# A change to a kernel

A Trainium2 kernel in raw Bass. Each change is traced through the code before it is run; then its result is given, and at the end why.

## The inputs

From the reference program:

~~~python
kernel_name = 'mk_cond_seq_d4_seqx_r4_98c09a'
~~~

The reference program's inputs, by name, type and shape:

~~~text
x: float32 [2, 1024, 256]
cond_1024: float32 [2, 256]
L0_cond_attention_weights: float32 [256, 16]
L0_cond_temperature: float32 [1, 1, 16]
L0_cond_values: float32 [256, 16, 64]
L0_cond_operator: float32 [1024, 256]
L0_cond_ff1: float32 [512, 256]
L0_cond_ff1_bias: float32 [1, 1, 256]
L0_cond_ff2: float32 [256, 256]
L0_cond_ff2_bias: float32 [1, 1, 256]
L0_cond_ln_gamma: float32 [256]
L0_cond_ln_beta: float32 [256]
L1_cond_norm1_w: float32 [256]
L1_cond_film1_w: float32 [256, 512]
L1_cond_film1_b: float32 [512]
L1_cond_q_w: float32 [256, 256]
L1_cond_q_b: float32 [256]
L1_cond_k_w: float32 [256, 256]
L1_cond_k_b: float32 [256]
L1_cond_v_w: float32 [256, 256]
L1_cond_v_b: float32 [256]
L1_cond_proj_w: float32 [256, 256]
L1_cond_proj_b: float32 [256]
L1_cond_norm2_w: float32 [256]
L1_cond_film2_w: float32 [256, 512]
L1_cond_film2_b: float32 [512]
L1_cond_mlp_w1: float32 [256, 1024]
L1_cond_mlp_b1: float32 [1024]
L1_cond_mlp_w2: float32 [1024, 256]
L1_cond_mlp_b2: float32 [256]
L2_cond_ln_g: float32 [256]
L2_cond_ln_b: float32 [256]
L2_cond_Wg: float32 [256, 256]
L2_cond_bg: float32 [256]
L2_cond_Wb: float32 [256, 256]
L2_cond_bb: float32 [256]
L2_cond_Wqkv: float32 [768, 256]
L2_cond_bqkv: float32 [768]
L2_cond_Wp: float32 [256, 256]
L2_cond_bp: float32 [256]
L2_cond_W1: float32 [1024, 256]
L2_cond_b1: float32 [1024]
L2_cond_W2: float32 [256, 1024]
L2_cond_b2: float32 [256]
L3_cond_W_ada: float32 [256, 256]
L3_cond_b_ada: float32 [256]
L3_cond_ln1_g: float32 [256]
L3_cond_ln1_b: float32 [256]
L3_cond_Wqkv: float32 [3072, 256]
L3_cond_qn_g: float32 [64]
L3_cond_qn_b: float32 [64]
L3_cond_kn_g: float32 [64]
L3_cond_kn_b: float32 [64]
L3_cond_Wout: float32 [256, 1024]
L3_cond_mlp_g: float32 [256]
L3_cond_mlp_b: float32 [256]
L3_cond_Wgate: float32 [8, 256]
L3_cond_fc1s: float32 [8, 1024, 256]
L3_cond_b1s: float32 [8, 1024]
L3_cond_fc2s: float32 [8, 256, 1024]
L3_cond_b2s: float32 [8, 256]
~~~

## The kernel

This version passes the check below. Parts that the changes do not touch are left out, as marked.

~~~python
from contextlib import ExitStack
import concourse.bass as bass
from concourse import mybir
F32 = mybir.dt.float32
BF16 = mybir.dt.bfloat16
F32R = mybir.dt.float32r
U32 = mybir.dt.uint32
ALU = mybir.AluOpType
ACT = mybir.ActivationFunctionType
AX = mybir.AxisListType
P = 128
B, S, D = 2, 1024, 256
# ... lines 13 to 17 left out
TC = C // P
# ... lines 19 to 85 left out
class Film:
# ... lines 87 to 111 left out
    def dve_gains(self, dve):
# ... lines 113 to 119 left out
        for i in range(2):
            for k in range(KF):
                dve.tensor_scalar(g["gain"][:, i, k, :], raw[:, i, k, :], 1.0, nw[i][:, k:k + 1],
                                  ALU.add, ALU.mult).then_inc(self.made, 1)
                dve.tensor_copy(g["shift"][:, i, k, :], raw[:, i, KF + k, :]).then_inc(self.made, 1)
# ... lines 125 to 266 left out
def layer0(nc, sems, g, w, w1, w2, w3):
    EPS_ATT, EPS_LN = 1e-30, 1e-6
    FT = H * 64 // P
    with Stage(nc, sems, "l0") as s:
# ... lines 271 to 304 left out
        (wload, awl, atts, attmax, attexp, attr, sel_m, selr, cum, rbs, cvs, rbc, ats, ops, opc, f1s, f1c, f2s,
         f2d, ch, lnd, pl, dens, los, stats, rstds, rload, whi, vlo, olo, chi, clo, ahi, alo, ohi, gained, shifted) = [s.sem(n) for n in (
             "weights", "aw", "att_scores", "att_max", "att_exp", "att_rows", "sel_made", "sel_rounded", "cumsum",
             "rb_sum", "cv_sum", "rb_copied", "at_made", "op_sum", "op_copied", "ff1_sum", "ff1_copied",
             "ff2_sum", "ff2_added", "dve_step", "normed", "pool_step", "weights_times_count", "weights_lo", "stats",
# ... lines 310 to 331 left out
        def _(pool):
# ... lines 333 to 355 left out
            def finish(c):
                for t in range(c * TC, (c + 1) * TC):
                    pool.wait_ge(lnd, t + 1)
                    pool.tensor_tensor(X[:, t, :], X[:, t, :], gam[:, :], ALU.mult).then_inc(gained, 1)
                    pool.wait_ge(gained, t + 1)
                    pool.tensor_tensor(X[:, t, :], X[:, t, :], bet[:, :], ALU.add).then_inc(shifted, 1)
# ... lines 362 to 364 left out
            for c in range(NC):
# ... lines 366 to 388 left out
                if c >= 1:
                    finish(c - 1)
            finish(NC - 1)
        @block.scalar
        def _(act):
# ... lines 394 to 423 left out
            for c in range(NC):
# ... lines 425 to 446 left out
                act.wait_ge(stats, c + 1)
# ... lines 448 to 535 left out
        def _(dve):
# ... lines 537 to 583 left out
            for c in range(NC):
# ... lines 585 to 623 left out
                dve.reciprocal(rstd[:, ts], rstd[:, ts]).then_inc(stats, 1)
# ... lines 625 to 628 left out
class NormTurn:
    def __init__(self, s, X, gain, shift, ident, banks, eps, mean=True, bufs=2, name="norm"):
        self.X, self.gain, self.shift, self.ident, self.banks = X, gain, shift, ident, banks
# ... lines 632 to 659 left out
    def act_root(self, act, c):
        act.wait_ge(self.inverse, c + 1)
        ts = slice(c * TC, (c + 1) * TC)
        act.activation(self.rstd[:, ts], self.rstd[:, ts], ACT.Sqrt).then_inc(self.root, 1)
    def dve_norm(self, dve, c):
        dve.wait_ge(self.root, c + 1)
        if c >= 2:
            dve.wait_ge(self.turned, (c - 1) * KF)
        for t in range(TC):
            tt = c * TC + t
            slot = self.xn[:, (c % 2) * TC + t, :]
            if self.mean:
                ins = dve.tensor_scalar(slot, self.X[:, tt, :], self.mv[:, tt, 0:1], self.rstd[:, tt:tt + 1],
                                        ALU.subtract, ALU.mult)
            else:
                ins = dve.tensor_scalar(slot, self.X[:, tt, :], self.rstd[:, tt:tt + 1], None, ALU.mult)
        ins.then_inc(self.normed, 1)
# ... lines 677 to 685 left out
    def act_scale(self, act, c):
        b = c * C // S
        for kf in range(KF):
            act.wait_ge(self.turned, c * KF + kf + 1)
            act.activation(self.out[:, c % self.bufs, kf, :], self.banks[kf][:, :], ACT.Identity,
                           bias=self.shift[:, kf, b:b + 1], scale=self.gain[:, kf, b:b + 1]).then_inc(self.ready, 1)
    def dve_start(self, dve):
        for c in range(2):
            self.dve_stats(dve, c)
            self.dve_norm(dve, c)
    def dve_next(self, dve, c):
        if c + 2 < NC:
            self.dve_norm(dve, c + 2)
        if c + 3 < NC:
            self.dve_stats(dve, c + 3)
    def act_start(self, act):
        self.act_root(act, 0)
        self.act_root(act, 1)
        self.act_scale(act, 0)
    def act_next(self, act, c):
        if c + 1 < NC:
            self.act_scale(act, c + 1)
        if c + 2 < NC:
            self.act_root(act, c + 2)
# ... lines 710 to 716 left out
def layer1_qkv(nc, sems, g, w, w2):
    with Stage(nc, sems, "l1qkv") as s:
# ... lines 719 to 724 left out
        nt = NormTurn(s, g["X"], g["gain"][:, 0], g["shift"][:, 0], g["ident"], bank[0:2], 1e-6, mean=False)
        kept, loaded, scaled, qks, qkc, vs, vc, qkh, qkl, vh, vl = (s.sem(n) for n in (
# ... lines 727 to 745 left out
        def _(act):
            nt.act_start(act)
            act.wait_ge(loaded, 96)
            act.activation(bqs[:, :], bq[:, :], ACT.Copy, scale=SC).then_inc(scaled, 1)
            act.wait_ge(scaled, 1)
# ... lines 751 to 764 left out
        def _(pe):
            nt.pe_turn(pe, 0)
            pe.wait_ge(loaded, 96)
            for c in range(NC):
# ... lines 769 to 779 left out
                for t in range(TC):
                    if c >= 1 and t % 2 == 0:
                        pe.wait_ge(vc, (c - 1) * TC + t + 2)
# ... lines 783 to 789 left out
        def _(dve):
# ... lines 791 to 793 left out
            def values(c):
# ... lines 795 to 797 left out
                for t in range(TC):
# ... lines 799 to 801 left out
                    dve.tensor_tensor(vf[:, t, :], bank[6 + t // 2][:, (t % 2) * D:(t % 2 + 1) * D],
                                      bv[:, :], ALU.add).then_inc(vc, 1)
                for t in range(TC):
                    dve.wait_ge(vc, c * TC + t + 1)
# ... lines 806 to 821 left out
def layer1_attention(nc, sems, g, w):
    with Stage(nc, sems, "l1att") as s:
# ... lines 824 to 848 left out
        def _(pe):
            use = [0]
            def turn(t):
                pe.wait_ge(exps, t + 1)
                for half in range(2):
                    if use[0] >= 2:
                        pe.wait_ge(emptied, use[0] - 1)
                    for i in range(TC):
                        mm = pe.transpose(ring[use[0] % 2][:, i * P:(i + 1) * P],
                                          prob[:, t % 2, (half * TC + i) * P:(half * TC + i + 1) * P], ident[:, :])
                    mm.then_inc(filled, 1)
                    use[0] += 1
# ... lines 861 to 884 left out
            for t in range(T + 1):
# ... lines 886 to 896 left out
                if t >= 1:
                    turn(t - 1)
# ... lines 899 to 902 left out
        def _(dve):
# ... lines 904 to 910 left out
            def residual(gr):
                if gr == 0:
                    dve.wait_ge(xbs, T)
                for half in range(2):
                    dve.wait_ge(filled, use[0] + 1)
                    for i in range(2):
                        t = gr * TC + half * 2 + i
                        ins = dve.scalar_tensor_tensor(X[:, t, :], ring[use[0] % 2][:, i * D:(i + 1) * D],
                                                       inv[:, t:t + 1], X[:, t, :], ALU.mult, ALU.add)
                    ins.then_inc(emptied, 1)
                    use[0] += 1
            for t in range(T + 1):
# ... lines 923 to 925 left out
                if t >= 1:
                    empty(t - 1)
                    if t % TC == 0:
# ... lines 929 to 932 left out
                        residual(gr)
# ... lines 934 to 959 left out
def layer1_mlp(nc, sems, g, w):
    F = 4 * D // P
    with Stage(nc, sems, "l1mlp") as s:
# ... lines 963 to 972 left out
        nt = NormTurn(s, X, g["gain"][:, 1], g["shift"][:, 1], g["ident"], bank[0:2], 1e-6, mean=False)
# ... lines 974 to 1003 left out
        def _(act):
# ... lines 1005 to 1009 left out
            nt.act_root(act, 0)
            high(range(2))
            nt.act_root(act, 1)
            nt.act_scale(act, 0)
            high(range(2, 4))
            for c in range(2, NC):
                nt.act_root(act, c)
# ... lines 1017 to 1065 left out
        def _(dve):
# ... lines 1067 to 1077 left out
            def residual(c):
                for t in range(c * TC, (c + 1) * TC):
                    dve.wait_ge(xbs, t + 1)
                    dve.wait_ge(downs, t // 2 + 1)
                    dve.tensor_tensor(X[:, t, :], bank[6 + t % TC // 2][:, (t % 2) * D:(t % 2 + 1) * D], xb[:, t, :],
                                      ALU.add).then_inc(downc, 1)
# ... lines 1084 to 1086 left out
            for c in range(NC):
                for j in range(F):
# ... lines 1089 to 1095 left out
                    if j == 4 and c + 2 < NC:
                        nt.dve_norm(dve, c + 2)
                if c >= 1:
                    residual(c - 1)
            residual(NC - 1)
class Heads:
# ... lines 1102 to 1104 left out
    def __init__(self, s, parts, V, out, ident, hd, vscale):
# ... lines 1106 to 1119 left out
        (self.scores, self.maxes, self.exps, self.invs, self.scaled, self.turned, self.emptied_d, self.emptied_a,
         self.outs, self.ocopied) = (s.sem(n) for n in (
             "scores", "maxes", "exps", "inverses", "scaled", "turned", "emptied_by_dve", "emptied_by_act",
# ... lines 1123 to 1163 left out
    def pe_program(self, pe):
# ... lines 1165 to 1176 left out
        def turn(g):
            pe.wait_ge(self.scaled, g + 1)
            self.need(pe, self.emptied_d, g)
            self.need(pe, self.emptied_a, g)
            for kk in range(TB):
                for half in range(2):
                    r = slice(half * P // 2, (half + 1) * P // 2)
                    mm = pe.transpose(self.ring[half][:, kk * P // 2:(kk + 1) * P // 2],
                                      self.prob[r, g % 4, kk * P:(kk + 1) * P], self.ident[r, r])
                    if kk == TB - 1:
                        mm.then_inc(self.turned, 1)
# ... lines 1188 to 1198 left out
        for g in range(TB * self.N + self.LAG + TB):
# ... lines 1200 to 1202 left out
            if 0 <= gt < TB * self.N:
                turn(gt)
# ... lines 1205 to 1219 left out
    def dve_program(self, dve):
        for g in range(TB * self.N + self.LAG):
# ... lines 1222 to 1227 left out
            if 1 <= g <= TB * self.N:
                q = (g - 1) % 4
                dve.wait_ge(self.exps, g)
                self.need(dve, self.scaled, g - 4)
# ... lines 1232 to 1252 left out
    def pool_program(self, pool):
        for g in range(TB * self.N):
            q = g % 4
            pool.wait_ge(self.invs, g + 1)
            pool.tensor_scalar(self.prob[:, q, :], self.prob[:, q, :], self.inv[:, q:q + 1], self.vscale,
                               ALU.mult, ALU.mult).then_inc(self.scaled, 1)
            if g >= self.ROUND and g % TB == 0 and (g - self.ROUND) // TB < self.side.PIECES:
                self.side.pool_split(pool, (g - self.ROUND) // TB)
class NarrowPairs:
# ... lines 1262 to 1267 left out
    def __init__(self, s, parts, V, out, ident, hd, vscale):
# ... lines 1269 to 1276 left out
        self.shift = s.sb("shift", [P, 4 * TB])
# ... lines 1278 to 1295 left out
    def sp_program(self, sp):
# ... lines 1297 to 1321 left out
        def place_shift(m):
            u = m % self.SLOTS
            sp.wait_ge(self.turned, m + 1)
            for h in range(2):
                for q in range(4):
                    r, row = 32 * q + h * 2 * TB, 64 * h + self.SPLIT
                    sp.dma_start(self.Q[row:row + 2, u, :].bitcast(F32).rearrange("a (t q w) -> a t q w", t=TB, q=4)[:, :, q, :],
                                 self.shift[r:r + 2 * TB, :]).then_inc(self.shifted, 16)
# ... lines 1330 to 1407 left out
    def dve_program(self, dve):
        for h in range(2):
            dve.memset(self.K[64 * h + 32:64 * h + 64, 0, :].bitcast(F32), 1.0).then_inc(self.ones, 1)
        for m in self.TURNS:
            for k in range(TB):
                mr, tr = self.ahead(m, k)
                if m == self.N - 2 and k == 4:
                    self.first.dve_inverse(dve, 0)
# ... lines 1416 to 1422 left out
                if tr == TB - 1:
# ... lines 1424 to 1432 left out
                    dve.transpose(self.shift[:, :], self.parts_nm[:, :].bitcast(F32)).then_inc(self.turned, 1)
# ... lines 1434 to 1472 left out
def layer2_qkv(nc, sems, g, w):
    HD = D // H
    with Stage(nc, sems, "l2qkv") as s:
# ... lines 1476 to 1481 left out
        nt = NormTurn(s, X, g["gain2"], g["shift2"], g["ident"], bank[0:2], 1e-5)
        sums, fulls, his, los, stored, vs, vc = (s.sem(n) for n in (
# ... lines 1484 to 1498 left out
        def _(act):
            nt.act_start(act)
            def qk(c):
                for n in range(4):
# ... lines 1503 to 1506 left out
                    act.activation(full[:, c % 2, n, :], bank[2 + n][:, :], ACT.Identity,
                                   bias=bc[:, m, i:i + 1]).then_inc(fulls, 1)
# ... lines 1509 to 1514 left out
        def _(pe):
            nt.pe_turn(pe, 0)
            for c in range(NC):
# ... lines 1518 to 1520 left out
                for n in range(4):
                    i, m = divmod(n, KF)
                    if c >= 1:
                        pe.wait_ge(fulls, (c - 1) * 4 + n + 1)
# ... lines 1525 to 1528 left out
                for t in range(TC):
                    if c >= 1 and t % 2 == 0:
                        pe.wait_ge(vc, (c - 1) * TC + t + 2)
# ... lines 1532 to 1538 left out
        def _(dve):
# ... lines 1540 to 1542 left out
            def split(c):
# ... lines 1544 to 1546 left out
                for n in range(4):
                    dve.wait_ge(fulls, c * 4 + n + 1)
# ... lines 1549 to 1552 left out
                for t in range(TC):
                    dve.wait_ge(vs, c * 2 + t // 2 + 1)
                    dve.tensor_tensor(V[:, b * H:(b + 1) * H, (c * TC + t) % TB, :],
                                      bank[6 + t // 2][:, (t % 2) * D:(t % 2 + 1) * D].rearrange("p (h d) -> p h d", h=H),
                                      bv, ALU.add).then_inc(vc, 1)
# ... lines 1558 to 1598 left out
def project_out(nc, sems, g, name, o):
    J, W = o.J, 32
    with Stage(nc, sems, name) as s:
# ... lines 1602 to 1606 left out
        tb = [s.ps(f"turned{kf}") for kf in range(KF)]
        lgb = s.ps("logits")
        zeroed, padded, his, los, sums, added, turned, xcopied, lgs, kept, back = (s.sem(n) for n in (
            "gate_zeros", "gate_weights", "out_hi", "out_lo", "sums", "added", "x_turned", "x_copied", "logits_made", "logits_kept", "logits_turned"))
# ... lines 1611 to 1624 left out
        def _(act):
            def copy(c):
                for kf in range(KF):
# ... lines 1628 to 1630 left out
                    act.activation(xT[:, c % 2, kf, :], tb[kf][:, :], ACT.Copy).then_inc(xcopied, 1)
# ... lines 1632 to 1641 left out
        def _(pe):
            def turn(c):
                pe.wait_ge(added, (c + 1) * TC)
                if c >= 1:
                    pe.wait_ge(xcopied, c * KF)
                for kf in range(KF):
                    for t in range(TC):
                        mm = pe.transpose(tb[kf][:, t * P:(t + 1) * P], X[:, c * TC + t, kf * P:(kf + 1) * P], ident[:, :])
                    mm.then_inc(turned, 1)
# ... lines 1651 to 1656 left out
            for c in range(NC):
                for t in range(TC):
                    n = c * 2 + t // 2
                    if n >= 4 and t % 2 == 0:
                        pe.wait_ge(added, (n - 3) * 2)
# ... lines 1662 to 1669 left out
                    if t == 1 and c >= 1:
                        turn(c - 1)
# ... lines 1672 to 1675 left out
            turn(NC - 1)
            logits(NC - 1)
            pe.wait_ge(kept, 1)
            for t in range(TC):
                mm = pe.transpose(tb[0][:, t * P:(t + 1) * P], byexpert[:, t * P:(t + 1) * P], ident[:, :])
            mm.then_inc(back, 1)
        @block.vector
        def _(dve):
# ... lines 1684 to 1692 left out
            for c in range(NC):
                for t in range(c * TC, (c + 1) * TC):
                    dve.wait_ge(sums, t // 2 + 1)
                    dve.tensor_tensor(X[:, t, :], bank[t // 2 % 4][:, (t % 2) * D:(t % 2 + 1) * D], X[:, t, :],
                                      ALU.add).then_inc(added, 1)
# ... lines 1698 to 1701 left out
            dve.wait_ge(back, 1)
            dve.tensor_copy(g["logits"][:, :, :].rearrange("p (c s) e -> p c s e", c=NC),
                            tb[0][:, :].rearrange("p (s c w) -> p c s w", s=TC, c=NC)[:, :, :, 0:E])
class ResultsL2:
    HD, J = D // H, KF
    SB = H * S // P
    def __init__(self, sems, g, out, w):
        (self.out, self.total), self.g, self.w = out, g, w
        V = g["V2"]
        early = V[:, 0:H, :, :].rearrange("p n t d -> p (n t d)")
        late = g["w2qkvT"]
        self.oT = [[early[:, i * C:(i + 1) * C] for i in range(4)],
                   [late[:, i * C:(i + 1) * C] for i in range(3)] + [g["l2_oT"][:, :]]]
        self.inv = V[:, H:2 * H, :, :].rearrange("p n t d -> p (n t d)").rearrange("p (c j w) -> p c j w", c=NC // B, j=self.J)
        self.bl, self.xbs = sems.sem("l2o_bias_loaded"), sems.sem("l2o_bias_added")
        self.sl, self.inverted, self.kept = ([sems.sem(f"l2o_{n}{b}") for b in range(B)] for n in ("sums", "inverted", "inverses_kept"))
        self.loaded, self.inv_loaded = ([sems.sem(f"l2o_{n}{c}") for c in range(NC)] for n in ("loaded", "inverses_loaded"))
        self.divided = sems.sem("l2o_divided")
    def flat(self, x, b):
        return x[b * H:(b + 1) * H, :].rearrange("n (a c) -> (n a) c", c=self.SB)
    def piece(self, c, j):
        b, i = c // (NC // B), c % (NC // B)
        return self.oT[b][i * self.J + j]
    def sp_bias(self, sp):
        sp.dma_start(self.g["br2p"][:, :], rows(self.w["bp"])).then_inc(self.bl, 16)
    def pool_bias(self, pool):
        X = self.g["X"]
        pool.wait_ge(self.bl, 16)
        for t in range(T):
            pool.tensor_tensor(X[:, t, :], X[:, t, :], self.g["br2p"][:, :], ALU.add).then_inc(self.xbs, 1)
    def sp_results(self, sp, b):
        sp.dma_start(self.g["l2_sums"][:, b, :], self.flat(self.total, b)).then_inc(self.sl[b], 16)
        for c in range(b * NC // B, (b + 1) * NC // B):
            n, at = P // self.HD, c * C % S
            for j in range(self.J):
                sp.dma_start(self.piece(c, j), self.out[b * H + j * n:b * H + (j + 1) * n, :, at:at + C]).then_inc(self.loaded[c], 16)
    def dve_inverse(self, dve, b):
        sm = self.g["l2_sums"][:, b, :]
        dve.wait_ge(self.sl[b], 16)
        dve.reciprocal(sm, sm).then_inc(self.inverted[b], 1)
    def sp_inverses(self, sp, b):
        sp.wait_ge(self.inverted[b], 1)
        sp.dma_start(self.flat(self.g["inverses"], b), self.g["l2_sums"][:, b, :]).then_inc(self.kept[b], 16)
        sp.wait_ge(self.kept[b], 16)
        for c in range(b * NC // B, (b + 1) * NC // B):
            if b == 1:
                sp.wait_ge(self.divided, NC // B * self.J)
            n, at = P // self.HD, c * C % S
            for j in range(self.J):
                src = self.g["inverses"][b * H + j * n:b * H + (j + 1) * n, at:at + C]
                sp.dma_start(self.inv[:, c % (NC // B), j, :],
                             src.unsqueeze(1).broadcast_to([n, self.HD, C])).then_inc(self.inv_loaded[c], 16)
    def dve_divide(self, dve, c):
        dve.wait_ge(self.loaded[c], 16 * self.J)
        dve.wait_ge(self.inv_loaded[c], 16 * self.J)
        for j in range(self.J):
            o = self.piece(c, j)
            dve.tensor_tensor(o, o, self.inv[:, c % (NC // B), j, :], ALU.mult).then_inc(self.divided, 1)
class NormTurnParts(NormTurn):
    def __init__(self, *args, **kw):
        super().__init__(*args, **kw)
        s, name = args[0], kw.get("name", "norm")
        self.parts = [s.sb(f"{name}_{n}", [P, self.bufs, KF, C], F32R) for n in ("hi", "lo")]
        self.written, self.split = s.sem(f"{name}_written"), s.sem(f"{name}_split")
    def act_scale(self, act, c):
        b = c * C // S
        if c >= self.bufs:
            act.wait_ge(self.split, (c - self.bufs + 1) * KF)
        for kf in range(KF):
            act.wait_ge(self.turned, c * KF + kf + 1)
            for to, sem in ((self.out[:, c % self.bufs, kf, :], self.written), (self.parts[0][:, c % self.bufs, kf, :], self.ready)):
                act.activation(to, self.banks[kf][:, :], ACT.Identity, bias=self.shift[:, kf, b:b + 1],
                               scale=self.gain[:, kf, b:b + 1]).then_inc(sem, 1)
    def dve_split(self, dve, c):
        for kf in range(KF):
            dve.wait_ge(self.written, c * KF + kf + 1)
            dve.wait_ge(self.ready, c * KF + kf + 1)
            dve.tensor_tensor(self.parts[1][:, c % self.bufs, kf, :], self.out[:, c % self.bufs, kf, :],
                              self.parts[0][:, c % self.bufs, kf, :].bitcast(F32), ALU.subtract).then_inc(self.split, 1)
    def wait_split(self, eng, c):
# ... lines 1782 to 1788 stand in the diff
        tb = s.ps("turns", (P, W))
        sumb = [s.ps(f"{n}_sum", (P, W)) for n in ("q", "k", "v")]
        nt = NormTurnParts(s, X, g["gain3"], g["shift3"], ident, [tb[:, kf * C:(kf + 1) * C] for kf in range(KF)], 1e-5)
        qk = s.sb("qk", [P, 2, 2 * W])
        sq = s.sb("sq", [P, 2 * W])
        xn = s.sb("xn", [P, 2 * W])
        ss, rstd = s.sb("ss", [P, 2, 2 * H]), s.sb("rstd", [P, 2, 2 * H])
        st2, mv2, rstd2 = s.sb("l2_st", [P, T, 6]), s.sb("l2_mv", [P, T, 2]), s.sb("l2_rstd", [P, T])
        heps = s.sb("head_eps", [P, 1])
        full = s.sb("full", [P, 2, W])
        vsb = s.sb("v", [P, 2, W])
        hi, lo = s.sb("hi", [P, 2, W], F32R), s.sb("lo", [P, 2, W], F32R)
        (sums, copied, squared, vs, vc, ch, inverse, root, normed, turned, fulls, his, los) = (s.sem(n) for n in (
            "qk_sum", "qk_copied", "squared", "v_sum", "v_copied", "chain", "inverse", "root", "normed", "turned",
            "full", "hi", "lo"))
        outs, added, ln2, inverse2, root2, scaled2, shifted2, done2, epsd = (s.sem(f"l2_{n}") for n in (
            "product", "added", "chain", "inverse", "root", "scaled", "shifted", "done", "head_eps"))
        stored, vstored = [s.sem(f"stored{i}") for i in range(2)], [s.sem(f"v_stored{i}") for i in range(2)]
        block = s.block()
        @block.sync
        def _(sp):
            o.sp_results(sp, 1)
            o.sp_inverses(sp, 1)
            for tt in range(T):
                b, at = tt // TB, tt % TB * P
                sp.wait_ge(vc, tt + 1)
                sp.dma_start(g["v3"][b, tt % TB, :, :], vsb[:, tt % 2, :]).then_inc(vstored[tt % 2], 16)
                for i in range(2):
                    for part, src, made in ((0, hi, his), (1, lo, los)):
                        sp.wait_ge(made, 2 * tt + i + 1)
                        sp.dma_start(g["q3k3"][i][part, b * H:(b + 1) * H, :, at:at + P].rearrange("(j a) d s -> (a d) j s", a=2),
                                     src[:, i, :].bitcast(F32).rearrange("p (j s) -> p j s", j=8)).then_inc(stored[i], 16)
            for i in range(2):
                sp.wait_ge(stored[i], T * 32)
                sp.wait_ge(vstored[i], T // 2 * 16)
        @block.tensor
        def _(pe):
            def turn(tt, i):
                n = 2 * tt + i
                pe.wait_ge(normed, tt + 1)
                if n >= 1:
                    pe.wait_ge(fulls, n)
                for j in range(8):
                    for h in range(2):
                        r = slice(h * P // 2, (h + 1) * P // 2)
                        mm = pe.transpose(tb[:, h * C + j * P // 2:h * C + (j + 1) * P // 2],
                                          xn[r, i * W + j * P:i * W + (j + 1) * P], ident[r, r])
                        if j == 7:
                            mm.then_inc(turned, 1)
            def out(c, bank):
                pe.wait_ge(o.divided, (c + 1) * J)
                for t in range(TC):
                    for jj in range(J):
                        mm = pe.matmul(bank[:, t * D:(t + 1) * D], o.piece(c, jj)[:, t * P:(t + 1) * P],
                                       wo[:, jj * D:(jj + 1) * D], start=jj == 0, stop=jj == J - 1)
                    if t % 2 == 1:
                        mm.then_inc(outs, 1)
            out(0, sumb[0])
            out(1, sumb[1])
            nt.pe_turn(pe, 0)
            pe.wait_ge(added, 2 * TC)
            for tt in range(T):
                c, t = divmod(tt, TC)
                if t == 0:
                    nt.wait_split(pe, c)
                for j in range(6):
                    i, half = divmod(j, 2)
                    if tt >= 1 and half == 0:
                        if i < 2:
                            pe.wait_ge(squared, (tt - 1) * 2 + i + 1)
                        else:
                            pe.wait_ge(vc, tt)
                    for kf in range(KF):
                        for p_, (x, y) in enumerate(PASSES):
                            mm = pe.matmul(sumb[i][:, half * C:(half + 1) * C], nt.parts[x][:, c % 2, kf, t * P:(t + 1) * P],
                                           wp[y][:, (kf * 6 + j) * C:(kf * 6 + j + 1) * C],
                                           start=kf == 0 and p_ == 0, stop=kf == KF - 1 and p_ == 2)
                    if half:
                        mm.then_inc(sums if i < 2 else vs, 1)
# ... lines 1868 to 1882 stand in the diff
                turn(T - 1, i)
        @block.scalar
        def _(act):
            def root_l2(c):
                cs = slice(c * TC, (c + 1) * TC)
                act.wait_ge(inverse2, c + 1)
                act.activation(rstd2[:, cs], rstd2[:, cs], ACT.Sqrt).then_inc(root2, 1)
            root_l2(0)
            root_l2(1)
            nt.act_root(act, 0)
            nt.act_scale(act, 0)
            nt.act_root(act, 1)
            def round_hi(tt, i):
                act.wait_ge(fulls, 2 * tt + i + 1)
                if tt >= 1:
                    act.wait_ge(stored[i], tt * 32)
                act.activation(hi[:, i, :], full[:, i, :], ACT.Copy).then_inc(his, 1)
            for tt in range(T):
                if tt in LATER:
                    if LATER[tt] >= 2:
                        act.wait_ge(vs, (LATER[tt] - 1) * TC)
                    nt.act_scale(act, LATER[tt])
                if tt >= 2:
                    act.wait_ge(normed, tt - 1)
                for i in range(2):
                    act.wait_ge(sums, tt * 2 + i + 1)
                    act.activation(qk[:, tt % 2, i * W:(i + 1) * W], sumb[i][:, :], ACT.Copy).then_inc(copied, 1)
                    if tt >= 1 and i == 0:
                        act.wait_ge(inverse, tt)
                    act.activation(sq[:, i * W:(i + 1) * W], sumb[i][:, :], ACT.Square).then_inc(squared, 1)
                if tt >= 1:
                    round_hi(tt - 1, 0)
                act.wait_ge(vs, tt + 1)
                if tt >= 2:
                    act.wait_ge(vstored[tt % 2], tt // 2 * 16)
                act.activation(vsb[:, tt % 2, :], sumb[2][:, :], ACT.Copy).then_inc(vc, 1)
                act.wait_ge(inverse, tt + 1)
                if tt == 0:
                    act.wait_ge(epsd, 1)
# ... lines 1922 to 1931 stand in the diff
        def _(dve):
            n = [0]
            def step(ins):
                n[0] += 1
                ins.then_inc(ch, 1)
                dve.wait_ge(ch, n[0])
            def scaled(tt, i):
                dve.wait_ge(turned, 2 * (2 * tt + i + 1))
                if tt >= 1:
                    dve.wait_ge(los, 2 * (tt - 1) + i + 1)
                dve.tensor_scalar(full[:, i, :].rearrange("p (j h q) -> p j h q", j=8, h=2),
                                  tb[:, :].rearrange("p (h j q) -> p j h q", h=2, j=8), g["headln"][:, 2 * i:2 * i + 1],
                                  g["headln"][:, 2 * i + 1:2 * i + 2], ALU.mult, ALU.add).then_inc(fulls, 1)
            def residual(c, bank):
                for t in range(TC):
                    tt = c * TC + t
                    dve.wait_ge(outs, tt // 2 + 1)
                    dve.tensor_tensor(X[:, tt, :], bank[:, t * D:(t + 1) * D], X[:, tt, :], ALU.add).then_inc(added, 1)
            steps = [0]
            def stats(c):
                cs = slice(c * TC, (c + 1) * TC)
                for t in range(c * TC, (c + 1) * TC):
                    dve.wait_ge(added, t + 1)
                    dve.bn_stats(st2[:, t, :], X[:, t, :]).then_inc(ln2, 1)
                for i, t in enumerate(range(c * TC, (c + 1) * TC)):
                    dve.wait_ge(ln2, steps[0] + i + 1)
                    dve.bn_aggr(mv2[:, t, :], st2[:, t, :]).then_inc(ln2, 1)
                dve.wait_ge(ln2, steps[0] + 2 * TC)
                dve.tensor_scalar(rstd2[:, cs], mv2[:, cs, 1], eps, None, ALU.add).then_inc(ln2, 1)
                steps[0] += 2 * TC + 1
                dve.wait_ge(ln2, steps[0])
                dve.reciprocal(rstd2[:, cs], rstd2[:, cs]).then_inc(inverse2, 1)
            def centre(c):
                if c >= 2:
                    dve.wait_ge(nt.turned, (c - 1) * KF)
                for t in range(TC):
                    tt = c * TC + t
                    dve.scalar_tensor_tensor(nt.xn[:, c % 2 * TC + t, :], X[:, tt, :], mv2[:, tt, 0:1],
                                             g["rgain2"][:, tt // TB, :], ALU.subtract, ALU.mult).then_inc(scaled2, 1)
            def finish(c):
                dve.wait_ge(root2, c + 1)
                for t in range(TC):
                    tt = c * TC + t
                    dve.wait_ge(scaled2, tt + 1)
                    dve.wait_ge(shifted2, tt + 1)
                    dve.scalar_tensor_tensor(X[:, tt, :], nt.xn[:, c % 2 * TC + t, :], rstd2[:, tt:tt + 1], X[:, tt, :],
                                             ALU.mult, ALU.add).then_inc(done2, 1)
# ... lines 1979 to 1998 stand in the diff
                    nt.dve_split(dve, LATER[tt])
                dve.wait_ge(squared, (tt + 1) * 2)
                dve.tensor_reduce(ss[:, u, :], sq[:, :].rearrange("p (n d) -> p n d", d=HD), AX.X, ALU.add).then_inc(inverse, 1)
                if tt >= 1:
                    scaled(tt - 1, 1)
                dve.wait_ge(root, tt + 1)
                step(dve.reciprocal(rstd[:, u, :], rstd[:, u, :]))
                dve.tensor_tensor(xn[:, :].rearrange("p (n d) -> p n d", d=HD),
# ... lines 2007 to 2027 stand in the diff
            pool.memset(heps[:, :], 1e-5).then_inc(epsd, 1)
            def shift(c):
                for t in range(c * TC, (c + 1) * TC):
                    pool.wait_ge(scaled2, t + 1)
                    pool.tensor_tensor(X[:, t, :], X[:, t, :], g["rshift2"][:, t // TB, :], ALU.add).then_inc(shifted2, 1)
# ... lines 2033 to 2040 stand in the diff
                    pool.wait_ge(his, 2 * tt + i + 1)
                    pool.tensor_tensor(lo[:, i, :], full[:, i, :], hi[:, i, :].bitcast(F32), ALU.subtract).then_inc(los, 1)
class ExpertWeights:
    F = 4 * D // P
    QW = 4
    def __init__(self, nc, sems, sb, w):
        self.w = w
        F = self.F
        self.n1, self.n2 = sb("moe_n1", [P, 2, KF * 4 * D]), sb("moe_n2", [P, 2, F * D])
        self.w1T = [sb(f"moe_w1T_{n}", [P, 2, KF * 4 * D], F32R) for n in ("hi", "lo")]
        self.w2T = [sb(f"moe_w2T_{n}", [P, 2, F * D], F32R) for n in ("hi", "lo")]
        self.loaded = [[sems.sem(f"moe_w{m + 1}_loaded{i}") for i in range(2)] for m in range(2)]
        self.high = [sems.sem(f"moe_w{m + 1}_hi") for m in range(2)]
        self.split = [sems.sem(f"moe_w{m + 1}_lo") for m in range(2)]
    def load(self, sp, e, m):
        if e >= 2:
            sp.wait_ge(self.split[m], (e - 1) * self.QW)
        dst, src = ((self.n1, "fc1T"), (self.n2, "fc2T"))[m]
        to = dst[:, e % 2, :].rearrange("p (k n) -> p k n", n=self.w[src].shape[2])
        sp.dma_start(to, self.w[src][e, :, :].rearrange("(k p) n -> p k n", p=P)).then_inc(self.loaded[m][e % 2], 16)
    def round_high(self, act, e, m, q):
        if q == 0:
            act.wait_ge(self.loaded[m][e % 2], 16 * (e // 2 + 1))
        act.activation(self.place(0, e, m, q), self.raw(e, m, q), ACT.Copy).then_inc(self.high[m], 1)
    def low(self, eng, e, m, q):
        eng.wait_ge(self.high[m], e * self.QW + q + 1)
        eng.tensor_tensor(self.place(1, e, m, q), self.raw(e, m, q), self.place(0, e, m, q).bitcast(F32),
                          ALU.subtract).then_inc(self.split[m], 1)
    def wait_split(self, eng, e, m):
        eng.wait_ge(self.split[m], (e + 1) * self.QW)
    def raw(self, e, m, q):
        return (self.n1, self.n2)[m][:, e % 2, q * C:(q + 1) * C]
    def place(self, part, e, m, q):
        return (self.w1T, self.w2T)[m][part][:, e % 2, q * C:(q + 1) * C]
def layer3_experts(nc, sems, g, w, out, ew):
    VALS = 6
    OHS = 2 * T
    STEPS = 15
    AHEAD = 3
    F, QW = ew.F, ew.QW
    PAIRS = F // 2
    with Stage(nc, sems, "choose") as s:
        X, ident = g["X"], g["ident"]
        bank = [s.ps(f"bank{i}") for i in range(6)]
        lb, cb = s.ps("logits"), s.ps("counts")
        y, spare = s.sb("y", [P, F, CAP]), s.sb("spare", [P, 2, KF * 2 * CAP])
        xn = s.sb("xn", [P, T, D])
        st, mv, rstd = s.sb("st", [P, T, 6]), s.sb("mv", [P, T, 2]), s.sb("rstd", [P, T])
        lg = s.sb("lg", [P, T, E])
        mx, tot = s.sb("mx", [P, T]), s.sb("tot", [P, T])
        gate = s.sb("gate", [P, E, T])
        same, below, tmp = s.sb("same", [P, P]), s.sb("below", [P, P]), s.sb("tmp", [P, P])
        G, gt, eq, rank, sel, pos = (s.sb(n, [P, P]) for n in ("G", "gt", "eq", "rank", "sel", "pos"))
        hit = spare[:, 0, 0:3 * P].rearrange("p (j q) -> p j q", j=3)
        zero = s.sb("zero", [P, P])
        cnt, off, need = s.sb("cnt", [P, 2]), s.sb("off", [P, 4]), s.sb("need", [P, 1])
        cnts, digit = s.sb("cnts", [P, 4]), s.sb("digit", [P, 4], U32)
        cur, cand, keep = s.sb("cur", [P, 1], U32), s.sb("cand", [P, 4], U32), s.sb("keep", [P, 4])
        posT = s.sb("posT", [P, E * T])
        slots = s.sb("slots", [P, P], BF16)
        above, posm = eq, gt
        valh = s.sb("val_halves", [P, E, T, CT, VALS], BF16)
        val = s.sb("val", [P, E, T, VALS], BF16)
        rest = s.sb("rest", [P, E, T])
        oh = s.sb("onehot", [P, OHS, P], BF16)
        nmean = s.sb("nmean", [P, T])
        part = s.sb("part", [P, 2, CT, VALS])
        (turned, copied, lgs, exped, summed, inverse, root, normed, made, ch, counts, cntd, gturned, posd, ohd, picked, vald,
         stored, ln, centred, split) = (s.sem(n) for n in (
             "turned", "copied", "logits_made", "exp", "gates_made", "inverse", "root", "normed", "masks_made", "chain",
             "counted", "counts_summed", "gates_turned", "pos_turned", "onehots", "picked", "values", "stored", "ln_chain", "centred",
             "gate_parts"))
        yodd = s.sem("y_hi_odd")
        indexed, halved = s.sem("indexed"), s.sem("values_by_half")
        idx, cgate = g["idx"], g["cgate"]
        b1, b2 = s.sb("b1", [P, E, F]), xn[:, T - E:T, :]
        tok = xn[:, 0:3 * CT, :].rearrange("p (u h) d -> p u h d", u=3)
        gT = spare[:, 0, :].rearrange("p (u k c) -> p u k c", u=2, k=KF)
        gp = [s.sb(f"gT_{n}", [P, 2, KF, CAP], F32R) for n in ("hi", "lo")]
        res = spare[:, 1, :].rearrange("p (u h d) -> p u h d", u=2, h=CT)
        yp = [s.sb(f"y_{n}", [P, 2, F, CAP], F32R) for n in ("hi", "lo")]
        tb, db = bank[0], bank[1]
# ... lines 2123 to 2218 left out
        def _(pe):
# ... lines 2220 to 2242 left out
            def tokens(e):
# ... lines 2244 to 2246 left out
                for kf in range(KF):
                    for h in range(CT):
                        mm = pe.transpose(tb[:, kf * CAP + h * P:kf * CAP + (h + 1) * P],
# ... lines 2250 to 2291 left out
        def _(act):
# ... lines 2293 to 2304 left out
            def tokens(e):
# ... lines 2306 to 2309 left out
                for kf in range(KF):
                    for to, sem in ((gT[:, e % 2, kf, :], gts), (gp[0][:, e % 2, kf, :], ghs)):
                        act.activation(to, tb[:, kf * CAP:(kf + 1) * CAP], ACT.Identity,
# ... lines 2313 to 2478 left out
def build(nc, d, out):
    w = [{short: d[f"L{i}_cond_{name}"] for short, name in SHORT[i].items()} for i in range(4)]
# ... lines 2481 to 2485 left out
    with ExitStack() as always:
# ... lines 2487 to 2493 left out
        sb(always, "shift", [P, 2, KF, B])
# ... lines 2495 to 2550 left out
def kernel(**inputs):
# ... lines 2552 to 2556 left out
    turned = {f"L{i}_cond_{name}" for i in range(4) for short, name in SHORT[i].items() if short.endswith("T")}
# ... lines 2558 to 2566 left out
~~~

## The check

Each version is built for the chip and then run in the instruction-level simulator with its race detector on. The run must end, and the outputs must be finite and agree with the reference within bounds. A version can fail by a data race, a semaphore race, a deadlock, NaN or inf, wrong values, a read of memory that it has not written, or a refusal by the build. The simulator fills memory that was never written with NaN and refuses most reads of bytes that still belong to an earlier tile.

## Change 1, to the kernel above

~~~diff
--- before.py
+++ after.py
@@ -1782,7 +1782,7 @@
         eng.wait_ge(self.split, (c + 1) * KF)
 def layer3_qkv(nc, sems, g, w, o):
     HD, W = 64, H * 64
-    OUT, LATER = {2: 2, 3: 3}, {1: 1, 7: 2, 9: 3}
+    OUT, LATER = {1: 2, 5: 3}, {2: 1, 6: 2, 10: 3}
     J, wo, eps = o.J, g["w2pT"], 1e-5
     with Stage(nc, sems, "l3qkv") as s:
         X, wp, ident = g["X"], (g["w3hi"], g["w3lo"]), g["ident"]
@@ -1868,15 +1868,15 @@
                     if j == 0 and tt in LATER:
                         pe.wait_ge(fulls, 2 * (tt - 1))
                         nt.pe_turn(pe, LATER[tt])
-                    if j == 0 and tt in OUT:
-                        pe.wait_ge(fulls, 2 * (tt - 1))
-                        out(OUT[tt], tb)
+                    if j == 1 and tt in OUT:
+                        pe.wait_ge(vc, tt)
+                        out(OUT[tt], sumb[2])
                     if tt >= 1 and j == 3:
                         if tt in LATER:
                             nt.wait_ready(pe, LATER[tt])
+                        turn(tt - 1, 0)
                         if tt in OUT:
                             pe.wait_ge(added, (OUT[tt] + 1) * TC)
-                        turn(tt - 1, 0)
                     if tt >= 1 and j == 4:
                         turn(tt - 1, 1)
             for i in range(2):
@@ -1922,10 +1922,10 @@
                 act.activation(rstd[:, tt % 2, :], ss[:, tt % 2, :], ACT.Sqrt, bias=heps[:, 0:1], scale=1.0 / HD).then_inc(root, 1)
                 if tt >= 1:
                     round_hi(tt - 1, 1)
-                if tt in (2, 3):
-                    root_l2(tt)
-                if tt in (5, 6):
-                    nt.act_root(act, tt - 3)
+                if tt in OUT:
+                    root_l2(OUT[tt])
+                if tt - 3 in OUT:
+                    nt.act_root(act, OUT[tt - 3])
             for i in range(2):
                 round_hi(T - 1, i)
         @block.vector
@@ -1979,20 +1979,19 @@
             def normed_in(c):
                 dve.wait_ge(done2, (c + 1) * TC)
                 nt.dve_stats(dve, c)
-            o.dve_inverse(dve, 1)
             residual(0, sumb[0])
             stats(0)
             centre(0)
+            finish(0)
+            normed_in(0)
+            o.dve_inverse(dve, 1)
+            nt.dve_norm(dve, 0)
             residual(1, sumb[1])
             stats(1)
-            finish(0)
-            normed_in(0)
+            nt.dve_split(dve, 0)
             centre(1)
-            nt.dve_norm(dve, 0)
             finish(1)
             normed_in(1)
-            nt.dve_split(dve, 0)
-            nt.dve_norm(dve, 1)
             for tt in range(T):
                 u = tt % 2
                 if tt in LATER:
@@ -2007,21 +2006,24 @@
                                   qk[:, u, :].rearrange("p (n d) -> p n d", d=HD),
                                   rstd[:, u, :].unsqueeze(2).broadcast_to([P, 2 * H, HD]), ALU.mult).then_inc(normed, 1)
                 if tt + 1 in OUT:
-                    residual(OUT[tt + 1], tb)
+                    residual(OUT[tt + 1], sumb[2])
                 scaled(tt, 0)
                 if tt == 0:
+                    nt.dve_norm(dve, 1)
                     o.dve_divide(dve, 2)
+                if tt == 3:
                     o.dve_divide(dve, 3)
-                if tt in (1, 2):
-                    stats(tt + 1)
-                if tt in (2, 3):
-                    centre(tt)
-                if tt in (3, 4):
-                    finish(tt - 1)
-                if tt in (4, 5):
-                    normed_in(tt - 2)
-                if tt in (5, 6):
-                    nt.dve_norm(dve, tt - 3)
+                for a, c in OUT.items():
+                    if tt == a - 1:
+                        stats(c)
+                    if tt == a:
+                        centre(c)
+                    if tt == a + 1:
+                        finish(c)
+                    if tt == a + 2:
+                        normed_in(c)
+                    if tt == a + 3:
+                        nt.dve_norm(dve, c)
             scaled(T - 1, 1)
         @block.gpsimd
         def _(pool):
@@ -2033,8 +2035,8 @@
             shift(0)
             shift(1)
             for tt in range(T):
-                if tt in (2, 3):
-                    shift(tt)
+                if tt - 1 in OUT:
+                    shift(OUT[tt - 1])
                 for i in range(2):
                     if tt >= 1:
                         pool.wait_ge(stored[i], tt * 32)
~~~

### Trace

1. The diff in order.
 - Constants: `OUT` {2:2,3:3} becomes {1:2,5:3}; `LATER` {1:1,7:2,9:3} becomes {2:1,6:2,10:3}.
 - PE: `out(OUT[tt], ...)` moves from `tb` after j 0 to `sumb[2]` after j 1, guarded by `vc`; `turn(tt - 1, 0)` moves ahead of the `added` wait.
 - ACT loop: `root_l2` and `nt.act_root` are keyed on `OUT`. The ACT preamble is not in the diff.
 - DVE preamble: `finish(0)`, `normed_in(0)`, `o.dve_inverse(dve, 1)` and `nt.dve_norm(dve, 0)` go ahead of `residual(1, ...)` and `stats(1)`; `nt.dve_norm(dve, 1)` leaves.
 - DVE loop: the residual reads `sumb[2]`; `nt.dve_norm(dve, 1)` enters at tt 0; `dve_divide(3)` moves to tt 3; the chunk steps are keyed on `OUT`.
 - Pool: `shift` is keyed on `tt - 1 in OUT`.

2. Sizes. T = 2048/128 = 16 and TB = 8. The `OUT` chunks 2, 3 and T tiles give NC = 4, TC = 4, C = 512. W = 1024, so `tb` and each of the three `sumb` are 4 KiB per partition, two banks each, eight in total. `out` writes 4 × 256 = 1024 columns, which fills one `sumb[2]` exactly, and each 256-column product stays inside one bank. No space or bounds issue arises.

3. PE's use of `sumb[2]`. Question: can `out(2, sumb[2])` at tt = 1 overwrite the V sum of tile 0? `pe.wait_ge(vc, tt)` asks for vc ≥ 1, which ACT raises with its copy out of `sumb[2]` for tile 0. The j = 4 matmuls then overwrite the product. Before them, at j = 3, stands `pe.wait_ge(added, (OUT[tt] + 1) * TC)`, that is added ≥ 12, raised by `residual(2, ...)` reading `sumb[2]`. At tt = 5 the pair is vc ≥ 5 and added ≥ 16. Both overlaps are closed by these waits.

4. DVE preamble, followed in its new order.
 - `residual(0, sumb[0])` waits outs ≥ 1 and 2; PE's `out(0, sumb[0])` raises them once `divided` ≥ J. It then raises added to 4.
 - `stats(0)` ends with `.then_inc(inverse2, 1)`: inverse2 = 1.
 - `centre(0)` raises scaled2 to 4.
 - `finish(0)` waits root2 ≥ 1, scaled2 and shifted2 to 4. ACT's first line `root_l2(0)` waits inverse2 ≥ 1 and raises root2 to 1. Pool's `shift(0)` raises shifted2 to 4. done2 reaches 4.
 - `normed_in(0)` waits done2 ≥ 4 and issues `nt.dve_stats(dve, 0)`; its body is left out, but `act_root` waits on `inverse`, which has to come from it.
 - `o.dve_inverse(dve, 1)` waits `sl[1]` ≥ 16, raised by `sp_results(sp, 1)` at the head of SP.
 - `nt.dve_norm(dve, 0)` begins `dve.wait_ge(self.root, c + 1)`: nt.root ≥ 1.

5. Question: can nt.root reach 1 at that point? It is raised by `act_root`, at `act.activation(..., ACT.Sqrt).then_inc(self.root, 1)`. `NormTurnParts` overrides `act_scale` but not `act_root` or `dve_norm`. The ACT preamble runs `root_l2(0)`, `root_l2(1)`, then `nt.act_root(act, 0)`. `root_l2(1)` begins `act.wait_ge(inverse2, c + 1)`, inverse2 ≥ 2. The second increment of inverse2 is the last line of `stats(1)`, and the new DVE order puts `stats(1)` after `nt.dve_norm(dve, 0)`. DVE therefore stands at nt.root ≥ 1 with inverse2 = 1, while ACT stands at inverse2 ≥ 2 with nt.root = 0. Each engine runs its own stream in order; the Trainium skill's PSUM page calls the ScalarE and VectorE queues strict FIFO. Neither can pass its wait.

6. Can any other engine break that cycle? inverse2 is incremented only in `stats`, which only DVE calls. nt.root is a semaphore of this stage's `nt`, raised only by ACT. In the old order `stats(1)` stood before `finish(0)` and before `nt.dve_norm(dve, 0)`, so inverse2 was 2 in time. The cycle holds on every schedule.

7. A second place in the DVE loop: tt = 0 with `if tt + 1 in OUT`. Now 1 is in `OUT`, so `residual(2, sumb[2])` runs in trip 0. Its first wait is outs ≥ 8//2 + 1 = 5. `out(0)` and `out(1)` give 4, so PE's `out(2, sumb[2])` is needed, and it opens with `pe.wait_ge(o.divided, (c + 1) * J)`, 3 × 2 = 6. The increments 5 and 6 come from `o.dve_divide(dve, 2)`, which stands later in the same DVE trip, after `scaled(tt, 0)`. Its data comes from `sp_inverses(sp, 1)` of this very stage, so no earlier stage supplies it. Under the old `OUT` this residual came in trip 1, after the divide. This is a second cycle, PE against DVE, behind the first.

8. Remaining places, briefly.
 - `nt.dve_norm(dve, 1)` at tt 0 precedes `pe_turn(1)` at PE's tt 2, and its root comes from the ACT preamble.
 - The later chunk steps run a−1 to a+3: for a = 1, trips 0 to 4; for a = 5, trips 4 to 8. `nt.dve_norm(2)` at trip 4 precedes PE's `pe_turn(2)` at tt 6, and that of chunk 3 at trip 8 precedes tt 10.
 - ACT takes `root_l2(2)` at tt 1 and `nt.act_root(2)` at tt 4; DVE's `finish(2)` comes at trip 2 and its norm at trip 4 after the root.
 - Pool's `shift(2)` comes at its trip 2 against `finish(2)` at DVE trip 2. No race is visible in these.

9. Weighing. Two circular waits are present, each certain. The preamble one is met first: DVE at `nt.dve_norm(dve, 0)` on nt.root ≥ 1 and ACT at `root_l2(1)` on inverse2 ≥ 2. It comes before any changed PSUM use is reached, so no wrong value or race should precede it. The forecast is that the layer 3 stage stops for ever in its preamble.

Verdict before the run: it deadlocks (chance of passing: 2 in 100).

### Result

The version deadlocked.

~~~text
DeadlockException: Deadlock detected!
simulate(): machine quiescent with 51 timeline(s) still parked — deadlock:
  core 0 I-10515: parked on SemWait { wait: SyncWait { sync_type: semaphore, id: 169, ant_name: Some("l3qkv_v_copied"), wait_mode: sem_ge_imm, wait_value: Some(1), wait_reg: None }, receive_overhead_ns: 0 }
  core 0 I-10699: parked on SemWait { wait: SyncWait { sync_type: semaphore, id: 160, ant_name: Some("l3qkv_norm_normed"), wait_mode: sem_ge_imm, wait_value: Some(1), wait_reg: None }, receive_overhead_ns: 29 }
  core 0 I-11971: parked on SemWait { wait: SyncWait { sync_type: semaphore, id: 181, ant_name: Some("l3qkv_l2_inverse"), wait_mode: sem_ge_imm, wait_value: Some(2), wait_reg: None }, receive_overhead_ns: 8 }
[cut]
~~~

## Trying a fix

Steps 5 and 7 found both cycles: `l2_inverse` ≥ 2 is ACT at `root_l2(1)`, `norm_normed` ≥ 1 is PE awaiting `nt.dve_norm(dve, 0)`; DVE's line is cut. ACT must follow DVE's new order, and `o.dve_divide(dve, 2)` must precede `residual(2, sumb[2])`.

~~~diff
--- before.py
+++ after.py
@@ -1889,7 +1889,7 @@
                 act.activation(rstd2[:, cs], rstd2[:, cs], ACT.Sqrt).then_inc(root2, 1)
             root_l2(0)
-            root_l2(1)
             nt.act_root(act, 0)
             nt.act_scale(act, 0)
+            root_l2(1)
             nt.act_root(act, 1)
             def round_hi(tt, i):
@@ -2006,4 +2006,6 @@
                                   qk[:, u, :].rearrange("p (n d) -> p n d", d=HD),
                                   rstd[:, u, :].unsqueeze(2).broadcast_to([P, 2 * H, HD]), ALU.mult).then_inc(normed, 1)
+                if tt == 0:
+                    o.dve_divide(dve, 2)
                 if tt + 1 in OUT:
                     residual(OUT[tt + 1], sumb[2])
@@ -2011,5 +2013,4 @@
                 if tt == 0:
                     nt.dve_norm(dve, 1)
-                    o.dve_divide(dve, 2)
                 if tt == 3:
                     o.dve_divide(dve, 3)
~~~

ACT now raises `nt.root` to 1 after `normed_in(0)`, so PE can turn chunk 0, and `stats(1)` feeds the later `root_l2(1)`. The divide raises `divided` to 6 before DVE waits for `outs` ≥ 5, after `dve_inverse` has released SP. Chunk 3 is divided at trip 3, before its residual at trip 4. The counts of the later trips close; the remaining risk is an ordering inside the left-out `dve_stats` or `pe_turn`. Chance of passing: 86 in 100.

The patched version passed the check.

The pass shows that the two moves together end the deadlock; neither hunk was tested alone, and the patched version was not run on a chip. It cures the fault and keeps the change's new DVE preamble and its `OUT` and `LATER`. `root_l2(1)` gives up its place ahead of `nt.act_scale(act, 0)`; in the change's DVE order `finish(1)` already stood behind that scaling, since `nt.dve_split(dve, 0)` ahead of it waits for `written` and `ready` of chunk 0. That PE's parked wait lies in `nt.pe_turn` rests on left-out lines.

## Why change 1 failed

An engine that runs its stream in order must not stand at a wait whose increment lies behind a wait for that same engine's later work. The rule follows from the code's waits and from the strict FIFO queues that step 5 takes from the Trainium skill. Before the change, `stats(1)` stood ahead of `nt.dve_norm(dve, 0)`, and chunk 2 was divided a trip before its residual. A chip would hang too (not run).

The trace in hindsight. The forecast of a deadlock was right, and step 5 decided it. Step 1 names `o.dve_inverse(dve, 1)` among the calls that go ahead, but it stood first and moves back behind `normed_in(0)`; the step also leaves out that `nt.dve_split(dve, 0)` moves ahead of `centre(1)`. Neither changes the verdict.

Step 7's second cycle is sound in the code, but the first one kept the failing run from reaching it. The patched version removes both, so its pass does not show the second cycle by itself.

Step 4 rested on the left-out body of `dve_stats` for `inverse`. Step 8's "No race is visible" was untested by the deadlocked run; the patched version, which goes through those trips, passed with the race detector on.

To carry over. When a change reorders one engine's stream, take each of its waits on another engine, list the waits that stand on that other engine ahead of the increment it needs, and check that what those waits need from the reordered engine is issued before it blocks there. Do the same where a loop key moves a consumer to an earlier trip, be it only ahead of its producer in the same trip.
